# Second batch's quantised-activation transposes moved from TensorE and VectorE to DMA transposes on the SP queue

A Trainium2 kernel in raw Bass, reviewed for correctness before it was run.

## The reference

~~~python
import numpy as np
import jax
import jax.numpy as jnp
def _softmax(x, axis=-1):
    return jax.nn.softmax(x, axis=axis)
def _gelu(x):
    return jax.nn.gelu(x, approximate=True)
def _silu(x):
    return jax.nn.silu(x)
def _sigmoid(x):
    return jax.nn.sigmoid(x)
def _layernorm(x, axis=-1, eps=1e-05):
    m = jnp.mean(x, axis=axis, keepdims=True)
    v = jnp.var(x, axis=axis, keepdims=True)
    return (x - m) / jnp.sqrt(v + eps)
def _scatter_add(tgt, idx, src, axis=0):
    return tgt.at[idx].add(src)
def _segment_sum(src, seg, n):
    return jax.ops.segment_sum(src, seg, n)
kernel_name = 'mk_flamingo_gated_d1_seqx_r4_0bcec6'
def setup_inputs(seed: int=0):
    np.random.seed(seed)
    _w = jnp.asarray
    def _rec_inputs():
        import jax
        import jax.numpy as jnp
        _rk = jax.random.key(seed)
        x = -0.000125 + 0.9999 * jax.random.normal(jax.random.fold_in(_rk, 1), (2, 512, 1024), jnp.float32)
        _lenS = 512 - jax.random.randint(jax.random.fold_in(_rk, 7), (2,), 0, max(1, 512 // 4) + 1, jnp.int32)
        _lenS2 = 1024 - jax.random.randint(jax.random.fold_in(_rk, 8), (2,), 0, max(1, 1024 // 4) + 1, jnp.int32)
        _ctx_4096P = jax.random.normal(jax.random.fold_in(_rk, 11), (2, 16, 1024), jnp.float32)
        _ctx_4096c = jax.random.dirichlet(jax.random.fold_in(_rk, 511), 0.3 * jnp.ones((16,), jnp.float32), (2, 1024))
        _ctx_4096t = jnp.einsum('bsk,bkd->bsd', _ctx_4096c, _ctx_4096P)
        _ctx_4096t = _ctx_4096t * jax.lax.rsqrt(jnp.mean(jnp.square(_ctx_4096t)) + 1e-12) * 0.953939
        ctx_4096 = -5.72187e-05 + 0.999849 * (_ctx_4096t + 0.3 * jax.random.normal(jax.random.fold_in(_rk, 611), (2, 1024, 1024), jnp.float32))
        _g = jax.random.normal(jax.random.fold_in(_rk, 9001), (2, 1), jnp.float32)
        _g = jnp.sign(_g) * jnp.maximum(jnp.abs(_g), 1.0) + (_g == 0) * 1.0
        g_xattn = _g[0]
        g_ffn = _g[1]
        return (x, ctx_4096, g_xattn, g_ffn)
    x, ctx_4096, g_xattn, g_ffn = _rec_inputs()
    def _L0_xattn_setup():
        import jax, jax.numpy as jnp
        import numpy as np
        QMIN = 0.0
        QMAX = 255.0
        def fake_quant(x, scale, zp):
            s = scale.reshape(())
            z = zp.reshape(())
            q = jnp.clip(jnp.round(x / s + z), QMIN, QMAX)
            return (q - z) * s
        key = jax.random.key(seed)
        k1, k2 = jax.random.split(key)
        B, M, K, N = (4, 512, 1024, 1024)
        x1 = jax.random.normal(k1, (B, M, K), dtype=jnp.float32)
        x2 = jax.random.normal(k2, (B, K, N), dtype=jnp.float32)
        x1_scale = jnp.full((1,), 8.0 / 255.0, dtype=jnp.float32)
        x1_zp = jnp.full((1,), 128.0, dtype=jnp.float32)
        x2_scale = jnp.full((1,), 8.0 / 255.0, dtype=jnp.float32)
        x2_zp = jnp.full((1,), 128.0, dtype=jnp.float32)
        return {'x1': x1, 'x2': x2, 'x1_scale': x1_scale, 'x1_zp': x1_zp, 'x2_scale': x2_scale, 'x2_zp': x2_zp}
    _L0_xattn_all = _L0_xattn_setup()
    _L0_xattn_in = {k: v for k, v in _L0_xattn_all.items() if k in ('x1_scale', 'x1_zp', 'x2_scale', 'x2_zp')}
    del _L0_xattn_all
    def _L0_ffn_setup():
        import jax, jax.numpy as jnp
        import numpy as np
        B, S, D, O, E, R = (4, 512, 1024, 1024, 8, 16)
        SCALING = 32.0 / 16.0
        MAX_THRESHOLD = 0.125
        key = jax.random.key(seed)
        ks = jax.random.split(key, 8)
        return {'x': jax.random.normal(ks[0], (B, S, D), jnp.float32), 'W_base': jax.random.normal(ks[1], (O, D), jnp.float32) * (1.0 / np.sqrt(D)), 'b_base': jax.random.normal(ks[2], (O,), jnp.float32) * 0.02, 'W_gate': jax.random.normal(ks[3], (E, D), jnp.float32) * (1.0 / np.sqrt(D)), 'W_thr': jax.random.normal(ks[4], (D,), jnp.float32) * (1.0 / np.sqrt(D)), 'b_thr': jax.random.normal(ks[5], (1,), jnp.float32) * 0.02, 'A_w': jax.random.normal(ks[6], (E, R, D), jnp.float32) * (1.0 / np.sqrt(D)), 'B_w': jax.random.normal(ks[7], (E, O, R), jnp.float32) * (1.0 / np.sqrt(R))}
    _L0_ffn_all = _L0_ffn_setup()
    _L0_ffn_in = {k: v for k, v in _L0_ffn_all.items() if k in ('W_base', 'b_base', 'W_gate', 'W_thr', 'b_thr', 'A_w', 'B_w')}
    del _L0_ffn_all
    return {'x': x, 'ctx_4096': ctx_4096, 'g_xattn': g_xattn, 'g_ffn': g_ffn, 'L0_xattn_x1_scale': _L0_xattn_in['x1_scale'], 'L0_xattn_x1_zp': _L0_xattn_in['x1_zp'], 'L0_xattn_x2_scale': _L0_xattn_in['x2_scale'], 'L0_xattn_x2_zp': _L0_xattn_in['x2_zp'], 'L0_ffn_W_base': _L0_ffn_in['W_base'], 'L0_ffn_b_base': _L0_ffn_in['b_base'], 'L0_ffn_W_gate': _L0_ffn_in['W_gate'], 'L0_ffn_W_thr': _L0_ffn_in['W_thr'], 'L0_ffn_b_thr': _L0_ffn_in['b_thr'], 'L0_ffn_A_w': _L0_ffn_in['A_w'], 'L0_ffn_B_w': _L0_ffn_in['B_w']}
def reference(x, ctx_4096, g_xattn, g_ffn, L0_xattn_x1_scale, L0_xattn_x1_zp, L0_xattn_x2_scale, L0_xattn_x2_zp, L0_ffn_W_base, L0_ffn_b_base, L0_ffn_W_gate, L0_ffn_W_thr, L0_ffn_b_thr, L0_ffn_A_w, L0_ffn_B_w):
    import jax
    import jax.numpy as jnp
    def _L0_xattn_ref(x1, x2, x1_scale, x1_zp, x2_scale, x2_zp):
        import jax, jax.numpy as jnp
        import numpy as np
        QMIN = 0.0
        QMAX = 255.0
        def fake_quant(x, scale, zp):
            s = scale.reshape(())
            z = zp.reshape(())
            q = jnp.clip(jnp.round(x / s + z), QMIN, QMAX)
            return (q - z) * s
        q1 = fake_quant(x1, x1_scale, x1_zp)
        q2 = fake_quant(x2, x2_scale, x2_zp)
        return jnp.matmul(q1, q2)
    def _L0_ffn_ref(x, W_base, b_base, W_gate, W_thr, b_thr, A_w, B_w):
        import jax, jax.numpy as jnp
        import numpy as np
        B, S, D, O, E, R = (4, 512, 1024, 1024, 8, 16)
        SCALING = 32.0 / 16.0
        MAX_THRESHOLD = 0.125
        base = jnp.einsum('bsd,od->bso', x, W_base) + b_base
        xf = x.reshape(-1, D)
        gate = jax.nn.softmax(xf @ W_gate.T, axis=-1)
        thr = jax.nn.sigmoid(xf @ W_thr + b_thr[0]) * MAX_THRESHOLD
        adapted = gate - thr[:, None]
        selected = (adapted >= 0).astype(x.dtype)
        w = adapted * selected
        wsum = jnp.sum(w, axis=-1, keepdims=True)
        wsum = jnp.where(wsum == 0, jnp.ones_like(wsum), wsum)
        w = w / wsum
        h = jnp.einsum('nd,erd->ner', xf, A_w)
        moe = jnp.einsum('ner,ne,eor->no', h, w, B_w) * SCALING
        return base + moe.reshape(base.shape)
    x = x + jnp.tanh(g_xattn[0]) * _L0_xattn_ref(_layernorm(x, axis=-1), ctx_4096, L0_xattn_x1_scale, L0_xattn_x1_zp, L0_xattn_x2_scale, L0_xattn_x2_zp)
    x = x + jnp.tanh(g_ffn[0]) * _L0_ffn_ref(_layernorm(x, axis=-1), L0_ffn_W_base, L0_ffn_b_base, L0_ffn_W_gate, L0_ffn_W_thr, L0_ffn_b_thr, L0_ffn_A_w, L0_ffn_B_w)
    return x
_drawn_inputs = setup_inputs
def setup_inputs(seed=0):
    import zlib
    import numpy as np
    out = dict(_drawn_inputs(seed))
    spreads = {}
    factors = {'L0_ffn_b_base': 62.626, 'L0_ffn_W_thr': 24.161}
    for name, (base, spread) in spreads.items():
        noise = np.random.default_rng([zlib.crc32(name.encode()), seed]).standard_normal(out[name].shape)
        drawn = base * np.exp(spread * noise) if base else spread * noise
        out[name] = jnp.asarray(drawn.astype(out[name].dtype))
    for name, factor in factors.items():
        out[name] = (out[name] * factor).astype(out[name].dtype)
    return out
~~~

## The kernel before

This version passed the check below.

Parts that the change does not touch are left out, as marked.

~~~python
from contextlib import ExitStack
import concourse.bass as bass
from concourse import mybir
F32 = mybir.dt.float32
F32R = mybir.dt.float32r
BF16 = mybir.dt.bfloat16
FP16 = mybir.dt.float16
U8 = mybir.dt.uint8
ALU = mybir.AluOpType
ACT = mybir.ActivationFunctionType
AX = mybir.AxisListType
P = 128
CENTRE = 128.0
EPS = 1e-5
SCALING = 2.0
MAX_THRESHOLD = 0.125
def gated_block(nc, x, ctx_in, g_x, g_f, x1_scale, x1_zp, x2_scale, x2_zp,
                W_base, b_base, W_gate, W_thr, b_thr, A_w, B_w, out):
    B, S, D = x.shape
    O = W_base.shape[0]
    E, R, _ = A_w.shape
    assert E * R == P and O == D
    KT = D // P
    MT = S // P
    T = B * MT
    H = 512
    NH = D // H
    KH = KT // NH
    CPH = KT // 2
    CPB = NH * CPH
    G = P + E + 1
    GP = G + G % 2
    WC = GP + O
    NP = 3
    step = -(-WC // (2 * NP)) * 2
    piece = [(i * step, min((i + 1) * step, WC)) for i in range(NP)]
    outp = [(max(GP - a, 0), max(a - GP, 0), b - max(a, GP)) for a, b in piece]
    NS = 6
    NW = 2
    NU = 3
    A1_AFTER = 3
    WH = O // P // NH
    OWN_W = 4
# ... lines 44 to 46 left out
    turn_of = {key: n // NS + 1 for n, key in enumerate(chunks)}
    early = [("A", 0, 0), ("A", 0, 1), ("gates", 0, 0)] + [("W", o, i) for o in range(2) for i in range(NH)]
    late = [("W", o, i) for o in range(2, O // P) for i in range(NH)] + [("B", 0, 0), ("B", 0, 1)]
    flips = [("q1", t) for t in range(MT)] + [("rows", 0), ("cols", 0, 0), ("cols", 0, 1)] + early
    flips += [("ln", 0, 0), ("ln", 0, 1)] + late[:3]
    for t in range(T):
        if t == A1_AFTER:
            flips += [("rows", 1), ("cols", 1, 0), ("cols", 1, 1)]
        if t == 0:
            flips += late[3:12]
        if t + 1 < T:
            flips += [("ln", t + 1, 0), ("ln", t + 1, 1)]
        flips += [("hw", t, 0)]
        if t == 0:
            flips += late[12:]
        if t + 2 == A1_AFTER:
            flips += [("q1", MT), ("q1", MT + 1)]
        if t + 1 == A1_AFTER:
            flips += [("q1", MT + 2), ("q1", MT + 3)]
    flip_no = {key: n for n, key in enumerate(flips)}
    flip_bank_of, before_in_bank, last_in_bank = {}, {}, {}
    n_alternate = 0
    for n, key in enumerate(flips):
        if key in early:
            i = (5, 0, 7, 6, 5, 0, 6)[early.index(key)]
        elif key in late:
            i = (5, 3, 7, 4, 5, 3, 4, 5, 3, 4, 5, 3, 4, 5)[late.index(key)]
        elif key[0] == "q1" and key[1] >= MT:
            i = (1, 2, 5, 4)[key[1] - MT]
        else:
            i = 6 + n_alternate % 2
            n_alternate += 1
        flip_bank_of[key] = i
        before_in_bank[key] = last_in_bank.get(i)
        last_in_bank[i] = key
    copies = [k for k in flips if k[0] == "q1"]
    col_sums = [k for k in flips if k[0] == "cols"]
    reads = [k for k in flips if k[0] not in ("q1", "cols")]
    split_keys = [k for k in reads if k[0] != "rows"]
    copy_no = {key: n for n, key in enumerate(copies)}
    read_no = {key: n for n, key in enumerate(reads)}
    split_no = {key: n for n, key in enumerate(split_keys)}
    col_adds = [(0, 0, 1), (0, 1, 1), (0, 0, 2), (0, 0, 3), (0, 1, 2), (0, 1, 3)]
    col_adds += [(1, 1, 0), (1, 1, 1), (1, 1, 2), (1, 0, 0), (1, 1, 3), (1, 0, 1), (1, 0, 2), (1, 0, 3)]
    own_col_adds = [(0, 0, 0), (0, 1, 0)]
    es = ExitStack()
    with es:
        def sb(name, shape, dt=F32):
            return es.enter_context(nc.sbuf_tensor(name, shape, dt))
        def sem(name):
            return es.enter_context(nc.semaphore(name))
# ... lines 98 to 102 left out
        q2u = sb("q2u", [P, NU, 2 * H], U8)
        q1 = sb("q1", [P, 2, D], BF16)
        q1T = sb("q1T", [P, KT, S], BF16)
        WTh = sb("WTh", [P, KT, WC], F32R)
        hw = sb("hw", [P, P])
# ... lines 108 to 114 left out
        ones_h = sb("ones_h", [P, P], FP16)
        colacc = sb("colacc", [P, NH, H], FP16)
        mhalf = sb("mhalf", [P, 1])
        prm = sb("prm", [P, 8])
# ... lines 119 to 124 left out
        with nc.sbuf_tensor("landing", [P, KT * WC + 2 * O + 4 * D], F32) as landing:
# ... lines 126 to 137 left out
        def home(key):
            return own_home[key] if key in own_home else ring[:, slot_of[key], :]
        bank = [es.enter_context(nc.psum_tensor(f"bank{i}", [P, H], F32)) for i in range(8)]
        S1, Z1, S2, Z2, GX, GF, BT_ = [prm[:, i:i + 1] for i in range(7)]
# ... lines 142 to 160 left out
        act_step = sem("act_step")
        s_tanh = sem("s_tanh")
        s_const = sem("s_const")
        bias_scaled = sem("bias_scaled")
        moments = [sem("ln1_moments"), sem("ln2_moments")]
        coefs = [sem("ln1_coefs"), sem("ln2_coefs")]
        q1_affine = sem("q1_affine")
        q1_ready = sem("q1_ready")
        ctx_affine = sem("ctx_affine")
        q2_ready = sem("q2_ready")
        flipped = sem("flipped")
        flip_hi = sem("flip_hi")
        col_added = sem("col_added")
        flip_read = sem("flip_read")
        q1T_copied = sem("q1T_copied")
        prod_ready = sem("prod_ready")
        x1_part = sem("x1_part")
        cols_scaled = sem("cols_scaled")
        cols_added = sem("cols_added")
        row_added = sem("row_added")
        ln_ready = sem("ln_ready")
        g_ready = sem("g_ready")
        max_ready = sem("max_ready")
        exp_ready = sem("exp_ready")
        hw_ready = sem("hw_ready")
        b_regrouped = sem("b_regrouped")
        base_part = sem("base_part")
        xb_ready = sem("xb_ready")
        out_part = sem("out_part")
        gates_loaded = sem("gates_loaded")
        s_stored = sem("s_stored")
# ... lines 192 to 207 left out
        def _(sp):
            def load_x(t):
                b, m = t // MT, t % MT
                sp.dma_start(xs[:, t, :], x[b, m * P:(m + 1) * P, :]).then_inc(x_loaded[t], 16)
            def load_own(key):
                dst, src = source(key)
                sp.dma_start(dst, src).then_inc(own_loaded[key], 16)
            def load(n):
                key = chunks[n]
                if n >= NS:
                    old = chunks[n - NS]
                    if old[0] == "ctx":
                        sp.wait_ge(ctx_affine, old[1] + 1)
                    elif old[0] == "B":
                        sp.wait_ge(b_regrouped, 1)
                    else:
                        last = (old[0], old[1], 0 if old[0] == "gates" else 1)
                        sp.wait_ge(flipped, flip_no[last] + 1)
                s = slot_of[key]
                if key[0] == "gates":
                    sp.dma_start(ring[0:E, s, :], W_gate).then_inc(slot_loaded[s], 16)
                    sp.dma_start(ring[E:E + 1, s, :], W_thr.rearrange("(a d) -> a d", a=1)).then_inc(gates_loaded, 16)
                else:
                    dst, src = source(key)
                    sp.dma_start(dst, src).then_inc(slot_loaded[s], 16)
            for t in range(MT):
                load_x(t)
            for c in range(CPB):
                load_own(("ctx", c))
            for n in range(NS):
                load(n)
            for o in range(OWN_W, O // P):
                load_own(("W", o))
            load_x(MT)
            load_x(MT + 1)
            load(NS)
            sp.dma_start(tb[:, :], b_base.rearrange("(a d) -> a d", a=1).to_broadcast([P, O])).then_inc(s_bias, 16)
            load_x(MT + 2)
            load_x(MT + 3)
            for n in range(NS + 1, len(chunks)):
                load(n)
            for t in range(T):
                b, m = t // MT, t % MT
                if t < T - 1:
                    sp.wait_ge(out_part, NP * (t + 1))
                    sp.dma_start(out[b, m * P:(m + 1) * P, :], xs[:, t, :]).then_inc(s_stored, 16)
                else:
                    for i, (_, c, n) in enumerate(outp):
                        sp.wait_ge(out_part, NP * t + i + 1)
                        sp.dma_start(out[b, m * P:(m + 1) * P, c:c + n], xs[:, t, c:c + n]).then_inc(s_stored, 16)
            sp.wait_ge(s_stored, 16 * (T - 1 + NP))
        def arrived(eng, key):
            if key in own_home:
                eng.wait_ge(own_loaded[key], 16)
                return
            eng.wait_ge(slot_loaded[slot_of[key]], 16 * turn_of[key])
        def split_views(key):
            kind, n, i = key
            src = bank[flip_bank_of[key]]
            if kind == "hw":
                return src[:, 0:P], hwTh[:, :], hwTl[:, :]
            if kind == "ln":
# ... lines 270 to 275 left out
            if kind == "gates":
                s = src[:, 0:KT * 16].rearrange("p (k c) -> p k c", k=KT)[:, :, 0:E + 1]
                return s, WTh[:, :, P:G], WTl[:, :, P:G]
            c0 = 0 if kind == "A" else GP + n * P
            s = src[:, :].rearrange("p (k c) -> p k c", k=KH)
            return s, WTh[:, i * KH:(i + 1) * KH, c0:c0 + P], WTl[:, i * KH:(i + 1) * KH, c0:c0 + P]
# ... lines 282 to 284 left out
        def _(pool):
# ... lines 286 to 301 left out
            def ln_coefs(i, t):
                pool.wait_ge(moments[i], 2 * (t + 1))
                ve, y, c, scale, bias = [cf[:, i, t, n:n + 1] for n in range(5)]
                if i == 0:
# ... lines 306 to 309 left out
                    nc.gpsimd.tensor_scalar(bias, c, scale, Z1, ALU.mult, ALU.add).then_inc(coefs[i], 1)
                else:
                    link(nc.gpsimd.tensor_tensor(scale, ve, mhalf[:, :], ALU.pow))
                    nc.gpsimd.tensor_tensor(bias, c, scale, ALU.mult).then_inc(coefs[i], 1)
            n_add = [0]
            def sum_k(c):
# ... lines 316 to 318 left out
                if k2 == 0:
                    nc.gpsimd.tensor_tensor(colacc[:, h, :], tiles[0], tiles[1], ALU.add).then_inc(col_added, 1)
                    n_add[0] += 1
                else:
                    for tile in tiles:
                        pool.wait_ge(col_added, n_add[0])
                        nc.gpsimd.tensor_tensor(colacc[:, h, :], colacc[:, h, :], tile, ALU.add).then_inc(col_added, 1)
                        n_add[0] += 1
            def add_columns(batch):
                pool.wait_ge(q1_affine, (batch + 1) * MT)
                for b, h, m in [c for c in col_adds if c[0] == batch]:
                    pool.wait_ge(cols_scaled, col_sums.index(("cols", b, h)) + 1)
                    if h == 0:
                        pool.wait_ge(x1_part, b * NH * MT + m + 1)
                    part = xs[:, b * MT + m, h * H:(h + 1) * H]
                    nc.gpsimd.tensor_tensor(part, part, colbc[:, h * H:(h + 1) * H], ALU.add).then_inc(cols_added, 1)
# ... lines 335 to 364 left out
        def _(act):
# ... lines 366 to 369 left out
            def affine_q1(t):
                if t >= 2:
                    act.wait_ge(q1_ready, t - 1)
                act.wait_ge(coefs[0], t + 1)
                nc.scalar.activation(q1u[:, t % 2, :], xs[:, t, :], ACT.Identity, bias=cf[:, 0, t, 4:5],
# ... lines 375 to 392 left out
            def split_hi(key):
                act.wait_ge(flipped, flip_no[key] + 1)
                if key[0] == "ln" and key[1] >= 2:
                    act.wait_ge(base_part, NP * (key[1] - 1))
                if key[0] == "hw" and key[1]:
                    act.wait_ge(base_part, NP * key[1])
                src, hi, _ = split_views(key)
                nc.scalar.copy(hi, src).then_inc(flip_hi, 1)
# ... lines 401 to 444 left out
            for t in range(T):
                if t + 1 == MT:
                    normalise(MT)
                if t == 0:
                    arrived(act, ("B", 0))
                    act.wait_ge(cols_added, NH * MT - len(own_col_adds))
                    act.wait_ge(x1_part, NH * MT)
                    nc.scalar.activation(colbc[:, :].rearrange("p (j e r) -> p e j r", j=8, e=E),
                                         ring[:, slot_of["B", 0], :].rearrange("p (e j r) -> p e j r", e=E, j=8),
# ... lines 454 to 463 left out
                if t == 0:
                    for key in late[12:]:
                        split_hi(key)
                if t + 2 < T and t + 2 != MT:
                    normalise(t + 2)
                if t + 3 == A1_AFTER:
                    affine_q1(MT)
                    affine_q1(MT + 1)
                    affine_ctx(CPB)
                    affine_ctx(CPB + 1)
                    affine_ctx(CPB + 2)
                if t + 2 == A1_AFTER:
                    affine_q1(MT + 2)
                    affine_q1(MT + 3)
                    affine_ctx(CPB + 3)
                    affine_ctx(CPB + 4)
                if t + 1 == A1_AFTER:
                    affine_ctx(CPB + 5)
                    affine_ctx(CPB + 6)
                    affine_ctx(CPB + 7)
                    scale_columns(1, 0)
                    scale_columns(1, 1)
        @block.vector
        def _(dve):
            n_step = [0]
            def link(ins):
                n_step[0] += 1
                ins.then_inc(dve_step, 1)
                dve.wait_ge(dve_step, n_step[0])
            def step(ins):
                n_step[0] += 1
                ins.then_inc(dve_step, 1)
            def copy_q1T(t):
                m = t % MT
                dve.wait_ge(flipped, flip_no["q1", t] + 1)
                if t == MT:
                    dve.wait_ge(prod_ready, NH * MT)
                nc.vector.tensor_copy(q1T[:, :, m * P:(m + 1) * P],
                                      bank[flip_bank_of["q1", t]][:, :].bitcast(BF16).rearrange("p (k c) -> p k c", k=KT)
                                      ).then_inc(q1T_copied, 1)
            def half_stats(i, t, h):
                b, m = t // MT, t % MT
                if i == 0:
                    dve.wait_ge(x_loaded[t], 16)
                else:
                    dve.wait_ge(x1_part, (b * NH + h) * MT + m + 1)
                    if (b, h, m) not in own_col_adds:
                        dve.wait_ge(cols_added, col_adds.index((b, h, m)) + 1)
                nc.vector.bn_stats(st[:, t, h, :], xs[:, t, h * H:(h + 1) * H]).then_inc(dve_step, 1)
                n_step[0] += 1
            def ln_moments(i, t, halves=range(NH)):
                for h in halves:
                    half_stats(i, t, h)
                ln_inputs(i, t)
            def ln_inputs(i, t):
                dve.wait_ge(dve_step, n_step[0])
                mean, var = mv[:, i, t, 0:1], mv[:, i, t, 1:2]
                link(nc.vector.bn_aggr(mv[:, i, t, :], st[:, t, :, :].rearrange("p a b -> p (a b)")))
                nc.vector.tensor_scalar(cf[:, i, t, 0:1], var, EPS, None, ALU.add).then_inc(moments[i], 1)
                nc.vector.tensor_scalar(cf[:, i, t, 2:3], mean, -1.0, None, ALU.mult).then_inc(moments[i], 1)
            def round_q1(t):
                dve.wait_ge(q1_affine, t + 1)
                if t >= 2:
                    dve.wait_ge(flipped, flip_no["q1", t - 2] + 1)
                nc.vector.tensor_scalar(q1[:, t % 2, :], q1u[:, t % 2, :], -CENTRE, None, ALU.add).then_inc(q1_ready, 1)
            def round_ctx(c):
                b, h, k2 = c // CPB, c % CPB // CPH, c % CPH
                dve.wait_ge(ctx_affine, c + 1)
                q = q2[:, 2 * k2:2 * k2 + 2, h * H:(h + 1) * H]
                if b:
                    dve.wait_ge(prod_ready, NH * MT)
                nc.vector.tensor_scalar(q, q2u[:, c % NU, :].rearrange("p (k n) -> p k n", k=2),
                                        -CENTRE, None, ALU.add).then_inc(q2_ready, 1)
            def row_term(b):
                dve.wait_ge(flipped, flip_no["rows", b] + 1)
                nc.vector.tensor_scalar(rt[:, b * MT:(b + 1) * MT], bank[flip_bank_of["rows", b]][:, 0:MT], RROW, BROW,
                                        ALU.mult, ALU.add).then_inc(flip_read, 1)
            def add_product(b, h, m):
                n = (b * NH + h) * MT + m
                dve.wait_ge(prod_ready, n + 1)
                if h and (b, h, m) not in own_col_adds:
                    dve.wait_ge(cols_added, col_adds.index((b, h, m)) + 1)
                part = xs[:, b * MT + m, h * H:(h + 1) * H]
                nc.vector.scalar_tensor_tensor(out=part, in0=bank[prod_bank(h, m)][:, :], scalar=CA, in1=part,
                                               op0=ALU.mult, op1=ALU.add).then_inc(x1_part, 1)
            def add_column(b, h, m):
                dve.wait_ge(cols_scaled, col_sums.index(("cols", b, h)) + 1)
                if h == 0:
                    dve.wait_ge(x1_part, b * NH * MT + m + 1)
                part = xs[:, b * MT + m, h * H:(h + 1) * H]
                link(nc.vector.tensor_tensor(part, part, colbc[:, h * H:(h + 1) * H], ALU.add))
            def split_lo(key):
                dve.wait_ge(flip_hi, split_no[key] + 1)
                src, hi, lo = split_views(key)
                nc.vector.tensor_tensor(lo, src, hi.bitcast(F32), ALU.subtract).then_inc(flip_read, 1)
            def gate_max(t):
                j = t % 2
                dve.wait_ge(g_ready, t + 1)
                nc.vector.tensor_reduce(gt[:, j, 1:2], bank[3 * j][:, P:P + E], AX.X, ALU.max,
                                        negate=True).then_inc(max_ready, 1)
            def gate_weights(t):
                j = t % 2
                g = gt[:, j, :]
                dve.wait_ge(exp_ready, 2 * t + 1)
                link(nc.vector.tensor_scalar(g[:, 3:4], g[:, 2:3], 1.0, 1.0 / MAX_THRESHOLD, ALU.add, ALU.mult))
                dve.wait_ge(exp_ready, 2 * (t + 1))
                link(nc.vector.reciprocal(g[:, 5:7], g[:, 3:5]))
                link(nc.vector.scalar_tensor_tensor(out=g[:, 16:16 + E], in0=g[:, 8:8 + E], scalar=g[:, 6:7],
# ... lines 572 to 577 left out
                if t:
                    dve.wait_ge(flipped, flip_no["hw", t - 1, 0] + 1)
                nc.vector.scalar_tensor_tensor(out=hw[:, :].rearrange("p (e r) -> p e r", e=E),
                                               in0=bank[3 * j][:, 0:P].rearrange("p (e r) -> p e r", e=E),
# ... lines 582 to 584 left out
            def finish(t):
                j = t % 2
                dve.wait_ge(xb_ready, t + 1)
                for i, (a, c, n) in enumerate(outp):
                    dve.wait_ge(base_part, NP * t + i + 1)
                    part = xs[:, t, c:c + n]
                    nc.vector.scalar_tensor_tensor(out=part, in0=bank[3 * j + i][:, a:a + n], scalar=TGF, in1=part,
                                                   op0=ALU.mult, op1=ALU.add).then_inc(out_part, 1)
            ln_moments(0, 0)
            ln_moments(0, 1)
            dve.wait_ge(scales_copied, 1)
            nc.vector.reciprocal(R1, S1).then_inc(s_recip, 1)
            nc.vector.reciprocal(R2, S2).then_inc(s_recip, 1)
# ... lines 598 to 600 left out
            round_q1(1)
            copy_q1T(0)
            round_ctx(0)
            copy_q1T(1)
            round_q1(2)
            round_ctx(1)
            copy_q1T(2)
            round_q1(3)
            round_ctx(2)
            copy_q1T(3)
            link(nc.vector.tensor_scalar(D1, Z1, -1.0, CENTRE, ALU.mult, ALU.add))
            link(nc.vector.tensor_scalar(D2, Z2, -1.0, CENTRE, ALU.mult, ALU.add))
            link(nc.vector.tensor_tensor(SS, S1, S2, ALU.mult))
            dve.wait_ge(s_tanh, 2)
            link(nc.vector.tensor_tensor(CA, SS, TGX, ALU.mult))
            nc.vector.tensor_tensor(D1C, CA, D1, ALU.mult).then_inc(s_const, 1)
            dve.wait_ge(s_const, 1)
            link(nc.vector.tensor_tensor(RROW, CA, D2, ALU.mult))
            link(nc.vector.tensor_tensor(Z1D, RROW, D1, ALU.mult))
# ... lines 620 to 634 left out
            split_lo(early[2])
            split_lo(early[3])
            add_product(0, 1, 1)
            for key in early[4:]:
                split_lo(key)
            add_product(0, 1, 2)
            split_lo(("ln", 0, 0))
            split_lo(("ln", 0, 1))
            add_product(0, 1, 3)
            for key in late[:3]:
                split_lo(key)
            ln_moments(1, 1)
            for key in late[3:10]:
                split_lo(key)
            for t in range(T):
                if t + 1 == A1_AFTER:
                    copy_q1T(MT)
                    copy_q1T(MT + 1)
                gate_max(t)
                gate_weights(t)
                if t == 0:
                    for key in late[10:12]:
                        split_lo(key)
                if t + 1 < T:
                    split_lo(("ln", t + 1, 0))
                    split_lo(("ln", t + 1, 1))
                split_lo(("hw", t, 0))
                if t == 0:
                    ln_moments(1, 2)
                    for key in late[12:]:
                        split_lo(key)
                    ln_moments(0, MT)
                    ln_moments(0, MT + 1)
                    ln_moments(1, 3)
                if t == A1_AFTER:
                    for m in range(1, MT):
                        ln_moments(1, MT + m)
                if t == 0:
                    ln_moments(0, MT + 2)
                if t + 2 == A1_AFTER:
                    ln_moments(0, MT + 3)
                    round_q1(MT)
                    round_q1(MT + 1)
                    round_ctx(CPB)
                    round_ctx(CPB + 1)
                    round_ctx(CPB + 2)
                if t + 1 == A1_AFTER:
                    round_q1(MT + 3)
                    round_ctx(CPB + 3)
                    round_ctx(CPB + 4)
                    round_ctx(CPB + 5)
                    copy_q1T(MT + 2)
                    copy_q1T(MT + 3)
                finish(t)
                if t + 2 == A1_AFTER:
                    round_q1(MT + 2)
                if t + 1 == A1_AFTER:
                    round_ctx(CPB + 6)
                    row_term(1)
                    round_ctx(CPB + 7)
                    add_product(1, 0, 0)
                    add_product(1, 0, 1)
                    add_product(1, 0, 2)
                    add_product(1, 0, 3)
                    add_product(1, 1, 0)
                    add_product(1, 1, 1)
                    add_product(1, 1, 2)
                    ln_moments(1, MT)
                    add_product(1, 1, 3)
        @block.tensor
        def _(pe):
            mm = nc.tensor.matmul
            def flip_bank(key):
                old = before_in_bank[key]
                if old and old in copy_no:
                    pe.wait_ge(q1T_copied, copy_no[old] + 1)
                elif old in col_sums:
                    pe.wait_ge(cols_scaled, col_sums.index(old) + 1)
                elif old:
                    pe.wait_ge(flip_read, read_no[old] + 1)
                return bank[flip_bank_of[key]]
            def flip_q1(t):
                pe.wait_ge(q1_ready, t + 1)
                pb = flip_bank(("q1", t))[:, :].bitcast(BF16)
                for k in range(KT):
                    ins = nc.tensor.transpose(pb[:, k * P:(k + 1) * P], q1[:, t % 2, k * P:(k + 1) * P], idb[:, :])
                ins.then_inc(flipped, 1)
            def row_sums(b):
                pe.wait_ge(q1T_copied, (b + 1) * MT)
                pb = flip_bank(("rows", b))
                for m in range(MT):
                    for k in range(KT):
                        ins = mm(pb[:, m:m + 1], q1T[:, k, m * P:(m + 1) * P], ones_b[:, 0:1],
                                 start=(k == 0), stop=(k == KT - 1))
                ins.then_inc(flipped, 1)
            def product_step(h, m, k):
                return mm(bank[prod_bank(h, m)][:, :], q1T[:, k, m * P:(m + 1) * P],
                          q2[:, k, h * H:(h + 1) * H], start=(k == 0), stop=(k == KT - 1))
            def product_chunk(k2, tiles):
                pe.wait_ge(q2_ready, k2 + 1)
                for m in tiles:
                    pe.wait_ge(q1T_copied, m + 1)
                    for k in (2 * k2, 2 * k2 + 1):
                        ins = product_step(0, m, k)
                    if k == KT - 1:
                        ins.then_inc(prod_ready, 1)
            def first_half(after_chunk):
                b = 1
                for k2 in range(CPH):
                    pe.wait_ge(q2_ready, b * NH * CPH + k2 + 1)
                    for m in range(MT):
                        if k2 == 0:
                            pe.wait_ge(q1T_copied, b * MT + (1 if m == 0 else MT))
                        if k2 == 0 and m == 3:
                            pe.wait_ge(out_part, NP * (A1_AFTER - 1) + 1)
                        for k in (2 * k2, 2 * k2 + 1):
                            ins = product_step(0, m, k)
                        if k == KT - 1:
                            ins.then_inc(prod_ready, 1)
                    if k2 in after_chunk:
                        after_chunk[k2]()
            def second_half(b, after_tile):
                for k2 in range(CPH):
                    pe.wait_ge(q2_ready, (b * NH + 1) * CPH + k2 + 1)
                    if b == 0:
                        column_step(1, k2)
                    for m in range(2):
                        for k in (2 * k2, 2 * k2 + 1):
                            ins = product_step(1, m, k)
                        if k == KT - 1:
                            ins.then_inc(prod_ready, 1)
                    if k2 == 2 and 0 in after_tile:
                        after_tile[0]()
                for m in range(1, MT):
                    if m >= 2:
                        pe.wait_ge(x1_part, b * NH * MT + m - 1)
                        for k in range(KT):
                            ins = product_step(1, m, k)
                        ins.then_inc(prod_ready, 1)
                    if m in after_tile:
                        after_tile[m]()
            def column_step(h, k2):
                pb = flip_bank(("cols", 0, h)) if k2 == 0 else bank[flip_bank_of["cols", 0, h]]
                pe.wait_ge(q2_ready, h * CPH + k2 + 1)
                for k in (2 * k2, 2 * k2 + 1):
# ... lines 780 to 782 left out
            def column_sums(h):
                pb = flip_bank(("cols", 1, h))
                pe.wait_ge(col_added, (h + 1) * (KT - 1))
                mm(pb[:, :], ones_h[:, :], colacc[:, h, :], start=True, stop=True).then_inc(flipped, 1)
            def flip_weight(key):
                if key[0] == "gates":
                    flip_gates()
                elif key[0] == "B":
                    flip_B(key[2])
                else:
                    flip_weights(*key)
            def flip_weights(kind, n, i):
# ... lines 795 to 818 left out
            def flip_ln(t):
                pe.wait_ge(ln_ready, t + 1)
                s = work[:, t % NW, :]
                for i in range(NH):
                    pb = flip_bank(("ln", t, i))
                    for k in range(KH):
# ... lines 825 to 827 left out
            def combined(t, i, weights=(), middle=None):
# ... lines 829 to 832 left out
                for k in range(KT):
# ... lines 834 to 836 left out
                    ins = mm(o, lo, WTh[:, k, a:b], start=False, stop=(k == KT - 1), skip_group_check=True)
                    if weights and k == 1:
                        pe.wait_ge(x1_part, NH * MT)
                    if weights and k:
                        flip_weight(weights.pop(0))
                    if middle and k == KT // 2:
                        middle()
                if i == 0:
# ... lines 845 to 849 left out
            def moe(t, pieces):
                j = t % 2
                pe.wait_ge(flip_read, read_no[late[-1] if t == 0 else ("hw", t, 0)] + 1)
                hi, lo = hwTh[:, :], hwTl[:, :]
                for i in pieces:
                    a, c, n = outp[i]
                    o = bank[3 * j + i][:, a:a + n]
                    mm(o, hi, BTh[:, c:c + n], start=False, stop=False, skip_group_check=True)
                    mm(o, hi, BTl[:, c:c + n], start=False, stop=False, skip_group_check=True)
                    mm(o, lo, BTh[:, c:c + n], start=False, stop=True, skip_group_check=True).then_inc(base_part, 1)
            def keep_busy(n):
                for _ in range(n):
                    mm(bank[1][:, 0:P], idb[:, :], idb[:, :], start=True, stop=True)
            def flip_early(a, b):
                pe.wait_ge(x1_part, MT)
# ... lines 865 to 867 left out
            pe.wait_ge(s_scales, 4 * 16)
            mm(bank[1][:, 256:260], ones_row[:, :], prow[:, 0:4], start=True, stop=True).then_inc(scales_spread, 1)
            pe.wait_ge(s_param, 3 * 16)
            mm(bank[2][:, 0:3], ones_row[:, :], prow[:, 4:7], start=True, stop=True).then_inc(params_spread, 1)
            pe.wait_ge(s_ident, 3 + 2 * (GP > G))
            pe.wait_ge(coefs[0], 1)
            keep_busy(32)
            flip_q1(0)
            keep_busy(6)
            flip_q1(1)
            keep_busy(6)
            product_chunk(0, (0, 1))
            flip_q1(2)
            product_chunk(1, (0, 1))
            flip_q1(3)
            product_chunk(0, (2, 3))
            row_sums(0)
# ... lines 885 to 892 left out
            flip_weight(late[0])
            pe.wait_ge(x1_part, NH * MT - 1)
            flip_weight(late[1])
            flip_weight(late[2])
            pe.wait_ge(flip_read, read_no[early[5]] + 1)
            for t in range(T):
                if t == A1_AFTER:
                    first_half({0: lambda: (row_sums(1), column_sums(0))})
                    pe.wait_ge(out_part, NP * t)
                    column_sums(1)
                    second_half(1, {})
                    pe.wait_ge(x1_part, 2 * NH * MT - 1)
                if t >= 2:
                    pe.wait_ge(out_part, NP * (t - 1))
                if t == 1:
                    pe.wait_ge(flip_read, read_no[late[-1]] + 1)
                pe.wait_ge(flip_read, read_no["ln", t, 1] + 1)
                combined(t, 0, late[3:10] if t == 0 else ())
                if t == 0:
                    for key in late[10:12]:
                        flip_weight(key)
                if t + 1 < T:
                    flip_ln(t + 1)
                if t == 0:
                    pe.wait_ge(flip_read, read_no[late[5]] + 1)
                if t == A1_AFTER:
                    pe.wait_ge(x1_part, 2 * NH * MT)
                if t + 1 == A1_AFTER:
                    pe.wait_ge(q1T_copied, MT + 2)
                combined(t, 1)
                flip_hw(t)
                if t == 0:
                    pe.wait_ge(flip_read, read_no[late[11]] + 1)
                if t == 0:
                    combined(t, 2, late[12:])
                else:
                    combined(t, 2, middle=lambda: moe(t, (0, 1)))
                if t + 2 == A1_AFTER or t + 1 == A1_AFTER:
                    pe.wait_ge(out_part, NP * t)
                    first = 2 * MT - 2 * (A1_AFTER - t)
                    flip_q1(first)
                    flip_q1(first + 1)
                moe(t, (0, 1, 2) if t == 0 else (2,))
_INS = ['x', 'ctx_4096', 'g_xattn', 'g_ffn', 'L0_xattn_x1_scale', 'L0_xattn_x1_zp', 'L0_xattn_x2_scale',
        'L0_xattn_x2_zp', 'L0_ffn_W_base', 'L0_ffn_b_base', 'L0_ffn_W_gate', 'L0_ffn_W_thr', 'L0_ffn_b_thr',
        'L0_ffn_A_w', 'L0_ffn_B_w']
def kernel(**inputs):
    import numpy as _np
    import concourse.bacc as _bacc
    from concourse import mybir as _mybir
    from concourse.bass_utils import run_bass_kernel_spmd as _run
    nc = _bacc.Bacc("TRN2", target_bir_lowering=False, num_devices=1)
    arrays, args = {}, []
    for name in _INS:
        a = _np.ascontiguousarray(inputs[name])
        arrays[f"in_{name}_dram"] = a
        args.append(nc.dram_tensor(f"in_{name}_dram", a.shape, _mybir.dt.from_np(a.dtype), kind="ExternalInput").ap())
    shape = inputs['x'].shape
    args.append(nc.dram_tensor("out_0_dram", shape, _mybir.dt.float32, kind="ExternalOutput").ap())
# ... lines 952 to 955 left out
~~~

## The change

For batch 1, the rounded bf16 tile `q1` is no longer transposed on TensorE into PSUM and copied out by VectorE. SP issues a `dma_start(..., transpose=True)` per tile straight into `q1T`, between its output stores. A new semaphore, `q1_transposed`, tells VectorE when a `q1` slot may be rewritten and tells TensorE when a column block of `q1T` may be read. This frees TensorE and VectorE time in blocks t = 1 and 2, and takes four flips out of banks 1, 2, 5 and 4.

~~~diff
--- before.py
+++ after.py
@@ -58,22 +58,16 @@
             flips += [("ln", t + 1, 0), ("ln", t + 1, 1)]
         flips += [("hw", t, 0)]
         if t == 0:
             flips += late[12:]
-        if t + 2 == A1_AFTER:
-            flips += [("q1", MT), ("q1", MT + 1)]
-        if t + 1 == A1_AFTER:
-            flips += [("q1", MT + 2), ("q1", MT + 3)]
     flip_no = {key: n for n, key in enumerate(flips)}
     flip_bank_of, before_in_bank, last_in_bank = {}, {}, {}
     n_alternate = 0
     for n, key in enumerate(flips):
         if key in early:
             i = (5, 0, 7, 6, 5, 0, 6)[early.index(key)]
         elif key in late:
             i = (5, 3, 7, 4, 5, 3, 4, 5, 3, 4, 5, 3, 4, 5)[late.index(key)]
-        elif key[0] == "q1" and key[1] >= MT:
-            i = (1, 2, 5, 4)[key[1] - MT]
         else:
             i = 6 + n_alternate % 2
             n_alternate += 1
         flip_bank_of[key] = i
@@ -172,8 +166,9 @@
         flip_hi = sem("flip_hi")
         col_added = sem("col_added")
         flip_read = sem("flip_read")
         q1T_copied = sem("q1T_copied")
+        q1_transposed = sem("q1_transposed")
         prod_ready = sem("prod_ready")
         x1_part = sem("x1_part")
         cols_scaled = sem("cols_scaled")
         cols_added = sem("cols_added")
@@ -229,8 +224,14 @@
                     sp.dma_start(ring[E:E + 1, s, :], W_thr.rearrange("(a d) -> a d", a=1)).then_inc(gates_loaded, 16)
                 else:
                     dst, src = source(key)
                     sp.dma_start(dst, src).then_inc(slot_loaded[s], 16)
+            def transpose_q1(t):
+                m = t % MT
+                sp.wait_ge(q1_ready, t + 1)
+                if m == 0:
+                    sp.wait_ge(prod_ready, NH * MT)
+                sp.dma_start(q1T[:, :, m * P:(m + 1) * P], q1[:, t % 2, :], transpose=True).then_inc(q1_transposed, 16)
             for t in range(MT):
                 load_x(t)
             for c in range(CPB):
                 load_own(("ctx", c))
@@ -250,8 +251,14 @@
                 b, m = t // MT, t % MT
                 if t < T - 1:
                     sp.wait_ge(out_part, NP * (t + 1))
                     sp.dma_start(out[b, m * P:(m + 1) * P, :], xs[:, t, :]).then_inc(s_stored, 16)
+                    if t + 3 == A1_AFTER:
+                        transpose_q1(MT)
+                        transpose_q1(MT + 1)
+                        transpose_q1(MT + 2)
+                    if t + 2 == A1_AFTER:
+                        transpose_q1(MT + 3)
                 else:
                     for i, (_, c, n) in enumerate(outp):
                         sp.wait_ge(out_part, NP * t + i + 1)
                         sp.dma_start(out[b, m * P:(m + 1) * P, c:c + n], xs[:, t, c:c + n]).then_inc(s_stored, 16)
@@ -495,10 +502,8 @@
                 ins.then_inc(dve_step, 1)
             def copy_q1T(t):
                 m = t % MT
                 dve.wait_ge(flipped, flip_no["q1", t] + 1)
-                if t == MT:
-                    dve.wait_ge(prod_ready, NH * MT)
                 nc.vector.tensor_copy(q1T[:, :, m * P:(m + 1) * P],
                                       bank[flip_bank_of["q1", t]][:, :].bitcast(BF16).rearrange("p (k c) -> p k c", k=KT)
                                       ).then_inc(q1T_copied, 1)
             def half_stats(i, t, h):
@@ -522,9 +527,11 @@
                 nc.vector.tensor_scalar(cf[:, i, t, 0:1], var, EPS, None, ALU.add).then_inc(moments[i], 1)
                 nc.vector.tensor_scalar(cf[:, i, t, 2:3], mean, -1.0, None, ALU.mult).then_inc(moments[i], 1)
             def round_q1(t):
                 dve.wait_ge(q1_affine, t + 1)
-                if t >= 2:
+                if t >= MT + 2:
+                    dve.wait_ge(q1_transposed, 16 * (t - 2 - MT + 1))
+                elif t >= 2:
                     dve.wait_ge(flipped, flip_no["q1", t - 2] + 1)
                 nc.vector.tensor_scalar(q1[:, t % 2, :], q1u[:, t % 2, :], -CENTRE, None, ALU.add).then_inc(q1_ready, 1)
             def round_ctx(c):
                 b, h, k2 = c // CPB, c % CPB // CPH, c % CPH
@@ -646,11 +653,8 @@
             ln_moments(1, 1)
             for key in late[3:10]:
                 split_lo(key)
             for t in range(T):
-                if t + 1 == A1_AFTER:
-                    copy_q1T(MT)
-                    copy_q1T(MT + 1)
                 gate_max(t)
                 gate_weights(t)
                 if t == 0:
                     for key in late[10:12]:
@@ -682,10 +686,8 @@
                     round_q1(MT + 3)
                     round_ctx(CPB + 3)
                     round_ctx(CPB + 4)
                     round_ctx(CPB + 5)
-                    copy_q1T(MT + 2)
-                    copy_q1T(MT + 3)
                 finish(t)
                 if t + 2 == A1_AFTER:
                     round_q1(MT + 2)
                 if t + 1 == A1_AFTER:
@@ -719,9 +721,12 @@
                 for k in range(KT):
                     ins = nc.tensor.transpose(pb[:, k * P:(k + 1) * P], q1[:, t % 2, k * P:(k + 1) * P], idb[:, :])
                 ins.then_inc(flipped, 1)
             def row_sums(b):
-                pe.wait_ge(q1T_copied, (b + 1) * MT)
+                if b == 0:
+                    pe.wait_ge(q1T_copied, MT)
+                else:
+                    pe.wait_ge(q1_transposed, 16 * MT)
                 pb = flip_bank(("rows", b))
                 for m in range(MT):
                     for k in range(KT):
                         ins = mm(pb[:, m:m + 1], q1T[:, k, m * P:(m + 1) * P], ones_b[:, 0:1],
@@ -743,9 +748,9 @@
                 for k2 in range(CPH):
                     pe.wait_ge(q2_ready, b * NH * CPH + k2 + 1)
                     for m in range(MT):
                         if k2 == 0:
-                            pe.wait_ge(q1T_copied, b * MT + (1 if m == 0 else MT))
+                            pe.wait_ge(q1_transposed, 16 * (m + 1))
                         if k2 == 0 and m == 3:
                             pe.wait_ge(out_part, NP * (A1_AFTER - 1) + 1)
                         for k in (2 * k2, 2 * k2 + 1):
                             ins = product_step(0, m, k)
@@ -916,23 +921,16 @@
                 if t == 0:
                     pe.wait_ge(flip_read, read_no[late[5]] + 1)
                 if t == A1_AFTER:
                     pe.wait_ge(x1_part, 2 * NH * MT)
-                if t + 1 == A1_AFTER:
-                    pe.wait_ge(q1T_copied, MT + 2)
                 combined(t, 1)
                 flip_hw(t)
                 if t == 0:
                     pe.wait_ge(flip_read, read_no[late[11]] + 1)
                 if t == 0:
                     combined(t, 2, late[12:])
                 else:
                     combined(t, 2, middle=lambda: moe(t, (0, 1)))
-                if t + 2 == A1_AFTER or t + 1 == A1_AFTER:
-                    pe.wait_ge(out_part, NP * t)
-                    first = 2 * MT - 2 * (A1_AFTER - t)
-                    flip_q1(first)
-                    flip_q1(first + 1)
                 moe(t, (0, 1, 2) if t == 0 else (2,))
 _INS = ['x', 'ctx_4096', 'g_xattn', 'g_ffn', 'L0_xattn_x1_scale', 'L0_xattn_x1_zp', 'L0_xattn_x2_scale',
         'L0_xattn_x2_zp', 'L0_ffn_W_base', 'L0_ffn_b_base', 'L0_ffn_W_gate', 'L0_ffn_W_thr', 'L0_ffn_b_thr',
         'L0_ffn_A_w', 'L0_ffn_B_w']
~~~

## The check

The check is the build for the chip, then a run in the instruction-level simulator with its race detector on. The run must end, and the outputs must be finite and agree with the reference within bounds. The ways it can end:

A. it passes
B. a data race: two accesses to the same memory (SBUF, PSUM or DRAM) that nothing orders, a PSUM bank conflict among them
C. a semaphore race: a wait that different increments can meet, or an increment or clear that is not ordered with a wait and can change what the wait sees
D. deadlock or hang: instructions wait on each other for ever, whether the build finds the cycle, the simulator stops, or the run times out
E. NaN or inf turns up in an output or on the way
F. wrong values: finite, but they differ from the reference by more than the check allows
G. a read of memory that was never written or still holds another tile's data, or an access out of bounds
H. the build refuses the kernel: no space, an operand or instruction that the hardware rules do not allow, or a check of the builder such as low-precision accumulation
I. the chip stops the program with an error

## The review, before the run

Numbers used: MT = 4, T = 8, NP = 3, A1_AFTER = 3, CPB = 8.

**`q1_transposed` (least trusted).** Four DMAs increment this one semaphore, 16 each. SP issues tiles 4, 5 and 6 in a row after the t = 0 store. Each is gated by `sp.wait_ge(q1_ready, t + 1)`, tile 4 also by `prod_ready`, and SP itself has no wait for the previous transpose.

VectorE runs `round_q1(MT)` and `round_q1(MT + 1)` back to back, so `q1_ready` reaches 5 and then 6. Transposes 4 and 5 can then be in flight together.

`round_q1(6)` next waits for `q1_transposed` >= 16 and overwrites `q1` slot 0, which transpose 4 reads. The DMA page of the Trainium skill says the increment of 16 is up to sixteen separate completions, and that DMAs on one queue do not complete in order. Nine from transpose 4 and seven from transpose 5 would meet the wait while slot 0 is still being read.

The same holds later:
- `round_q1(7)` waits for 32 while transpose 6 may be in flight beside 5.
- `first_half` waits for `16 * (m + 1)`, so 16, 32 and 48 can be met by mixtures.
- Only `row_sums(1)`, which waits for `16 * MT`, takes the full total.

The rest of the kernel avoids this pattern. `x_loaded[t]` and `own_loaded[key]` are one semaphore per load. `slot_loaded[s]` has one load in flight. `s_scales`, `s_param` and `s_stored` are waited on only at their totals. A detector should object to the partial wait itself, or else to the write of `q1` against the DMA read.

**Removed bank guard.** The deleted `pe.wait_ge(out_part, NP * t)` at t = 2 also held back `first_half` until `finish(1)` had read banks 3 to 5. `prod_bank` is not shown, but the m = 3 wait on `out_part` 7 suggests that m = 0 to 2 use those banks. The t = 2 wait asks only for 3, and the t = 3 wait for 6 comes after `first_half`.

An indirect order remains. `moe(2)` waits for `flip_read` of `("hw", 2, 0)`, which VectorE increments after `finish(1)` in its own order. This is safe if completion in order on VectorE counts, and a smaller data-race risk if not.

**Deadlock.**
- SP stalls in the t = 0 trip until `round_q1(6)`, which follows `finish(1)`. VectorE needs no store to get there, and all loads are issued before the store loop.
- Transpose 7 waits for `out_part` 6 and `q1_ready` 8. `round_q1(7)` needs transposes 4 and 5 only.
- `affine_q1(6)` and `affine_q1(7)` need `q1_ready` 5 and 6. No cycle found.

**Flip bookkeeping.** The q1 keys 4 to 7 leave `flips`, and every `flip_q1` and `copy_q1T` call for them goes too. `round_q1(4)` and `round_q1(5)` still use keys 2 and 3, which exist. `n_alternate` never counted the removed keys, so the other banks do not shift. The order in `flips` still matches TensorE's order.

**`q1T` reuse.** `sp.wait_ge(prod_ready, NH * MT)` precedes all four writes, and `row_sums(0)` comes earlier on TensorE. Safe.

**Banks 1 and 2 at t = 2.** `out_part` >= 3 covers `finish(0)`. The dropped `q1T_copied` wait protected only the removed flips. Safe.

**Operand rules.** bf16, 128 partitions, SBUF destination and the SP queue fit the skill's transpose constraints. Each 128-column block starts 256 bytes apart. The destination is `[128, 8, 128]` against a `[128, 1024]` source. Whether the builder accepts that and maps it as `out[p, k, c] = in[c, k*128 + p]` is not shown, so some risk of refusal or wrong layout remains.

**Numerics.** The values are integers moved as bf16, so the transpose adds no rounding. No new uninitialised read was found: `q1T` is full before its last wait, apart from the semaphore question.

Chances: A 12%, B 11%, C 57%, D 3%, E 1%, F 4%, G 1%, H 10%, I 1%.

Forecast: C

## The result

The version failed with a semaphore race.

~~~text
SemaphoreRace: DVE (I-920) waits for semaphore $155 q1_transposed >= 16, which can be met by SP (I-102) (incremented it to 16) and also by SP (I-104) (incremented it to 32): on hardware the wait may pass after either.
~~~

## The repair

A later version passed the same check. Against the failing version:

~~~diff
--- before.py
+++ after.py
@@ -161,19 +161,19 @@
         q1_affine = sem("q1_affine")
         q1_ready = sem("q1_ready")
         ctx_affine = sem("ctx_affine")
         q2_ready = sem("q2_ready")
         flipped = sem("flipped")
         flip_hi = sem("flip_hi")
         col_added = sem("col_added")
         flip_read = sem("flip_read")
         q1T_copied = sem("q1T_copied")
-        q1_transposed = sem("q1_transposed")
+        q1_transposed = [sem(f"q1_transposed{m}") for m in range(MT)]
         prod_ready = sem("prod_ready")
         x1_part = sem("x1_part")
         cols_scaled = sem("cols_scaled")
         cols_added = sem("cols_added")
         row_added = sem("row_added")
         ln_ready = sem("ln_ready")
         g_ready = sem("g_ready")
         max_ready = sem("max_ready")
         exp_ready = sem("exp_ready")
@@ -224,19 +224,19 @@
                     sp.dma_start(ring[E:E + 1, s, :], W_thr.rearrange("(a d) -> a d", a=1)).then_inc(gates_loaded, 16)
                 else:
                     dst, src = source(key)
                     sp.dma_start(dst, src).then_inc(slot_loaded[s], 16)
             def transpose_q1(t):
                 m = t % MT
                 sp.wait_ge(q1_ready, t + 1)
                 if m == 0:
                     sp.wait_ge(prod_ready, NH * MT)
-                sp.dma_start(q1T[:, :, m * P:(m + 1) * P], q1[:, t % 2, :], transpose=True).then_inc(q1_transposed, 16)
+                sp.dma_start(q1T[:, :, m * P:(m + 1) * P], q1[:, t % 2, :], transpose=True).then_inc(q1_transposed[m], 16)
             for t in range(MT):
                 load_x(t)
             for c in range(CPB):
                 load_own(("ctx", c))
             for n in range(NS):
                 load(n)
             for o in range(OWN_W, O // P):
                 load_own(("W", o))
             load_x(MT)
@@ -523,19 +523,19 @@
             def ln_inputs(i, t):
                 dve.wait_ge(dve_step, n_step[0])
                 mean, var = mv[:, i, t, 0:1], mv[:, i, t, 1:2]
                 link(nc.vector.bn_aggr(mv[:, i, t, :], st[:, t, :, :].rearrange("p a b -> p (a b)")))
                 nc.vector.tensor_scalar(cf[:, i, t, 0:1], var, EPS, None, ALU.add).then_inc(moments[i], 1)
                 nc.vector.tensor_scalar(cf[:, i, t, 2:3], mean, -1.0, None, ALU.mult).then_inc(moments[i], 1)
             def round_q1(t):
                 dve.wait_ge(q1_affine, t + 1)
                 if t >= MT + 2:
-                    dve.wait_ge(q1_transposed, 16 * (t - 2 - MT + 1))
+                    dve.wait_ge(q1_transposed[t - 2 - MT], 16)
                 elif t >= 2:
                     dve.wait_ge(flipped, flip_no["q1", t - 2] + 1)
                 nc.vector.tensor_scalar(q1[:, t % 2, :], q1u[:, t % 2, :], -CENTRE, None, ALU.add).then_inc(q1_ready, 1)
             def round_ctx(c):
                 b, h, k2 = c // CPB, c % CPB // CPH, c % CPH
                 dve.wait_ge(ctx_affine, c + 1)
                 q = q2[:, 2 * k2:2 * k2 + 2, h * H:(h + 1) * H]
                 if b:
                     dve.wait_ge(prod_ready, NH * MT)
@@ -719,19 +719,20 @@
                 pe.wait_ge(q1_ready, t + 1)
                 pb = flip_bank(("q1", t))[:, :].bitcast(BF16)
                 for k in range(KT):
                     ins = nc.tensor.transpose(pb[:, k * P:(k + 1) * P], q1[:, t % 2, k * P:(k + 1) * P], idb[:, :])
                 ins.then_inc(flipped, 1)
             def row_sums(b):
                 if b == 0:
                     pe.wait_ge(q1T_copied, MT)
                 else:
-                    pe.wait_ge(q1_transposed, 16 * MT)
+                    for done in q1_transposed:
+                        pe.wait_ge(done, 16)
                 pb = flip_bank(("rows", b))
                 for m in range(MT):
                     for k in range(KT):
                         ins = mm(pb[:, m:m + 1], q1T[:, k, m * P:(m + 1) * P], ones_b[:, 0:1],
                                  start=(k == 0), stop=(k == KT - 1))
                 ins.then_inc(flipped, 1)
             def product_step(h, m, k):
                 return mm(bank[prod_bank(h, m)][:, :], q1T[:, k, m * P:(m + 1) * P],
                           q2[:, k, h * H:(h + 1) * H], start=(k == 0), stop=(k == KT - 1))
@@ -743,19 +744,19 @@
                         ins = product_step(0, m, k)
                     if k == KT - 1:
                         ins.then_inc(prod_ready, 1)
             def first_half(after_chunk):
                 b = 1
                 for k2 in range(CPH):
                     pe.wait_ge(q2_ready, b * NH * CPH + k2 + 1)
                     for m in range(MT):
                         if k2 == 0:
-                            pe.wait_ge(q1_transposed, 16 * (m + 1))
+                            pe.wait_ge(q1_transposed[m], 16)
                         if k2 == 0 and m == 3:
                             pe.wait_ge(out_part, NP * (A1_AFTER - 1) + 1)
                         for k in (2 * k2, 2 * k2 + 1):
                             ins = product_step(0, m, k)
                         if k == KT - 1:
                             ins.then_inc(prod_ready, 1)
                     if k2 in after_chunk:
                         after_chunk[k2]()
             def second_half(b, after_tile):
~~~

## Why

The fault is one semaphore shared by four DMAs that can overlap. `transpose_q1` ends every transfer with `.then_inc(q1_transposed, 16)`. VectorE and TensorE then wait for partial totals of that semaphore.

Only `round_q1` makes VectorE wait on it, through `dve.wait_ge(q1_transposed, 16 * (t - 2 - MT + 1))`. With MT = 4 this asks for 16 at t = 6 and for 32 at t = 7. The tool's wait for 16 on DVE is therefore the one in `round_q1(6)`. The increments to 16 and 32 are the first two on SP, which in program order are `transpose_q1(4)` and `transpose_q1(5)`.

The order of events is as follows:
1. In the t = 1 trip VectorE runs `round_q1(MT)` and `round_q1(MT + 1)`, so `q1_ready` reaches 5 and then 6.
2. SP, past its t = 0 store, needs `sp.wait_ge(q1_ready, t + 1)`, that is 5 and 6, to issue both transposes, and before the first also `sp.wait_ge(prod_ready, NH * MT)`, a count that VectorE's `add_product(0, 1, 3)` has already waited for. Nothing makes it wait for the first to finish before it issues the second.
3. After `finish(1)` VectorE reaches `round_q1(6)` and waits for 16. It wants transpose 4 to have read slot 0 of `q1` (4 % 2 = 0), which tile 6 is about to overwrite.
4. Either transpose can supply the count, or a mixture of the two. The wait therefore does not show that transpose 4 is done.

The third transpose cannot meet this wait. It needs `q1_ready` at 7, which `round_q1(6)` gives only after the wait. That agrees with the message naming two increments only.

By the same arithmetic, the wait for 32 in `round_q1(7)` can be met while transpose 6 runs beside 4 or 5. The waits `pe.wait_ge(q1_transposed, 16 * (m + 1))` for m = 0 to 2 are equally ambiguous, because all four transposes may be in flight by then. The message names only the first of these waits, so the rest is from the code and not run. The wait for m = 3 and the wait in `row_sums(1)` for `16 * MT` are the full total and were sound.

The repair makes `q1_transposed` a list of MT semaphores. The increment becomes `.then_inc(q1_transposed[m], 16)`. Each semaphore receives exactly one DMA, since `transpose_q1` runs once for each of the tiles 4 to 7, so 16 has one possible source. The waits `dve.wait_ge(q1_transposed[t - 2 - MT], 16)` and `pe.wait_ge(q1_transposed[m], 16)` now name the tile they depend on. This cures the fault and does not merely silence the check: each wait is the full count of the transfer that owns the data.

The loop in `row_sums` over all four semaphores only follows the new data structure. No other line changes.

The repaired version passed with the same transposing `dma_start`, the same operand shapes and the same removed `out_part` guards. The build, the layout and the bank order therefore drew no objection in that run. The evidence does not show how the failing version would have behaved past the first report.

## On a chip

It could do harm: the Trainium skill's DMA page says that two DMAs in flight on one semaphore can fill each other's count, so a partial wait can pass before the intended data has landed. By the code, `round_q1(6)` could then overwrite a `q1` slot still being read, or TensorE could read a column block of `q1T` not yet written, giving wrong values that depend on timing. No chip run is shown, so how often the window would open is unknown.

## The review in hindsight

The review was right. The deciding step was to count which transposes can be in flight at the wait. It saw that `round_q1(MT)` and `round_q1(MT + 1)` raise `q1_ready` to 6 with nothing between the two transposes, then set that against the wait for 16 in `round_q1(6)`. This is the pair of increments in the tool's message.

The comparison with `x_loaded[t]`, `own_loaded[key]` and the semaphores waited on only at their totals showed the rule that the kernel otherwise keeps.

The review could have added that transpose 6 is held behind this wait by `q1_ready`, which bounds the ambiguity to two increments. Its statement that only `row_sums(1)` takes the full total overlooked `first_half` at m = 3, which also waits for 64. Its lesser worries, the removed bank guard and the operand shapes of the transpose, drew no objection when the repaired version ran with both unchanged.

## What to carry to other kernels

When work moves from a compute engine to DMA, recheck every running-count wait on it. A count such as `flipped` or `q1T_copied`, raised in order by one engine, does not carry over to several DMAs whose completions may mix. For each wait below the final total, list the DMAs that can be in flight at that moment. If more than one can raise the semaphore, give each in-flight transfer its own.
